# A change to a kernel

A Trainium2 kernel in raw Bass. Each change is traced through the code before it is run; then its result is given, and at the end why.

## The inputs

From the reference program:

~~~python
kernel_name = 'mk_gnn_resnorm_d4_gnn_r8_89de73'
~~~

The reference program's inputs, by name, type and shape:

~~~text
x: float32 [12500, 64]
src: int32 [200000]
dst: int32 [200000]
edge_type_33: int32 [200000]
edge_weight1: float32 [200000, 1]
L0_gnn_relation_emb: float32 [32, 64]
L1_gnn_msg_W: float32 [2, 64, 129]
L1_gnn_msg_b: float32 [2, 64]
L1_gnn_gru_Wih: float32 [2, 192, 64]
L1_gnn_gru_bih: float32 [2, 192]
L1_gnn_gru_Whh: float32 [2, 192, 64]
L1_gnn_gru_bhh: float32 [2, 192]
L2_gnn_W1_l: float32 [64, 16]
L2_gnn_b1: float32 [16]
L2_gnn_W1_r: float32 [64, 16]
L2_gnn_W2_l: float32 [16, 64]
L2_gnn_b2: float32 [64]
L2_gnn_W2_r: float32 [16, 64]
L3_gnn_W1_l: float32 [128, 64]
L3_gnn_b1: float32 [128]
L3_gnn_W1_r: float32 [128, 64]
L3_gnn_W2_l: float32 [64, 128]
L3_gnn_b2: float32 [64]
L3_gnn_W2_r: float32 [64, 128]
~~~

## The kernel

This version passes the check below. Parts that the changes do not touch are left out, as marked.

~~~python
import concourse.bass as bass
from concourse import mybir
from contextlib import ExitStack
FP32 = mybir.dt.float32
BF16 = mybir.dt.bfloat16
I32 = mybir.dt.int32
I16 = mybir.dt.int16
ALU = mybir.AluOpType
ACT = mybir.ActivationFunctionType
AX = mybir.AxisListType
P = 128
D = 64
N = 12500
NB = -(-N // P)
LAST = N - (NB - 1) * P
E = 200000
EP, EC = 125, E // 125
# ... lines 18 to 23 stand in the diff
ITERS = GROUPS // 2
W = D + 2
TW = 100
C_EE, C_NE, C_A, C_PP = 96, 97, 98, 99
RW = D + 2
CH = 5
HC = 40
NCH = HC // CH
GITERS = EC // HC // 2
KB = 7
# ... lines 34 to 42 left out
def build(nc, a, out):
    ctx = ExitStack()
    with ctx:
        def sb(name, shape, dt=FP32):
            return ctx.enter_context(nc.sbuf_tensor(name, shape, dt))
# ... lines 48 to 70 stand in the diff
        ident = sb("ident", [P, P])
# ... lines 72 to 82 stand in the diff
        w_cnt = flat_rel[0:D + 3, 6 * P:7 * P].rearrange("p (t c) -> p t c", t=2)
# ... lines 84 to 89 left out
        flat_rows = rows[:, :, :, :].rearrange("p a b c -> p (a b c)")
# ... lines 91 to 93 left out
        hist = flat_hot.bitcast(BF16)[0:EP, 0:2 * HC * NB].rearrange("p (h c b) -> p h c b", h=2, b=NB)
        flat_tab = tab[:, :, :].rearrange("p a b -> p (a b)")
        edges_in = acc[:, :, :].rearrange("p a b -> p (a b)").bitcast(I32)[0:EP, 0:4 * EC].rearrange("p (k c) -> p k c", k=4)
        later = flat_hot.bitcast(BF16)[0:EP, 2 * HC * NB:4 * HC * NB].rearrange("p (h c b) -> p h c b", h=2, b=NB)
        stage = flat_rows.bitcast(I32)[:, 0:2 * HC * 4].rearrange("p (h c k) -> p h c k", h=2, k=4)
# ... lines 99 to 105 left out
        bucket = flat_rows[:, 4000:4000 + 6 * NB].rearrange("p (k b) -> p k b", b=NB)
        bucket_i = flat_rows.bitcast(I32)[:, 4600:4600 + 2 * NB].rearrange("p (k b) -> p k b", b=NB)
# ... lines 108 to 115 stand in the diff
        rel_sq = flat_msg[:, 512:512 + 4 * D].rearrange("p (a b) -> p a b", b=D)
# ... lines 117 to 122 stand in the diff
            v = hot[:, at[0]:at[0] + KB * width].rearrange("p (b c) -> p b c", c=width)
            at[0] += KB * width
# ... lines 125 to 127 left out
        st_u = st_us[0]
        HB = NB // 2
# ... lines 130 to 139 stand in the diff
        arrived = sem("arrived")
# ... lines 141 to 145 left out
        rows_here = sem("rows_here")
        stores = sem("stores")
        cleared = sem("cleared")
# ... lines 149 to 162 stand in the diff
                for m in ("transposed", "sel_copied", "fetched", "fetch_copied", "asked", "answered", "coefficients", "mixed"):
# ... lines 164 to 167 left out
        block = ctx.enter_context(nc.Block())
        EPB = 5
        def over(v, w):
            return v.unsqueeze(2).to_broadcast([v.shape[0], v.shape[1], w])
# ... lines 172 to 174 left out
        def await_reg(eng, who, s, v):
            eng.wait_ge(s, v)
            eng.sem_inc(tick[who], 1)
# ... lines 178 to 192 left out
        def _(sp):
# ... lines 194 to 200 left out
            with sp.Fori(0, GROUPS) as g:
                for k in range(2):
                    sp.dma_start(pv[k][bass.ds(g, 1)].rearrange("a q t k -> (a q) t k"), fill).then_inc(filled, 16)
            sp.wait_ge(cleared, 2)
            sp.dma_start(relT[:, :], a["relT"]).then_inc(loads, 16)
            for j in range(4):
                sp.dma_start(relblk[R * j:R * j + R, j, 0:D], a["L0_gnn_relation_emb"]).then_inc(loads, 16)
            sp.dma_start(tab[:, 0:NB - 1, 0:D], a["x"][0:(NB - 1) * P, :].rearrange("(b p) d -> p b d", p=P)).then_inc(loads, 16)
            sp.dma_start(tab[0:LAST, NB - 1, 0:D], a["x"][(NB - 1) * P:N, :]).then_inc(loads, 16)
# ... lines 210 to 221 stand in the diff
                    for h in range(2):
                        await_reg(sp, "sp", rows_free, 2 * i + (m * FREE + h + 1))
                        sp.dma_start(pay[:, h, :, :],
                                     pv[k][bass.ds(2 * i + h, 1)].rearrange("a q t k -> (a q) t k")).then_inc(loaded[h], 16)
                sp.wait_ge(loaded[1], (m + 1) * LOADED)
                sp.wait_ge(loaded[0], (m + 1) * LOADED)
                meet(sp, BN[f"pass{m}"])
            def store_table(dst, srcv):
                nonlocal stored
                sp.dma_start(dst.rearrange("(b p) c -> p b c", p=P), srcv).then_inc(stores, 16)
                stored += 16
                sp.wait_ge(stores, stored)
# ... lines 234 to 259 left out
                sp.dma_start(b_c1[0:h, l:l + 1], a[names[4]]).then_inc(x_again, 16)
# ... lines 261 to 267 stand in the diff
            store_table(table_lin, y)
# ... lines 269 to 275 stand in the diff
                run_pass(4 + 2 * l, 1)
                sp.wait_ge(S["blk_back", 12 + l], NITERS)
                store_table(table_lin, big)
                meet(sp, BN[f"c{l}a"])
# ... lines 280 to 286 stand in the diff
                    sp.dma_start(out[0:(NB - 1) * P, :].rearrange("(b p) d -> p b d", p=P), xs[:, 0:NB - 1, :]).then_inc(stores, 16)
                    sp.dma_start(out[(NB - 1) * P:N, :], xs[0:LAST, NB - 1, :]).then_inc(stores, 16)
                    stored += 32
                    sp.wait_ge(stores, stored)
                    meet(sp, BN["c1b"])
        @block.gpsimd
        def _(pool):
            pool.wait_ge(filled, 2 * GROUPS * 16)
            for k in range(2):
                sent = S["sent", k]
                with pool.Fori(0, GITERS) as i:
                    for h in range(2):
                        await_reg(pool, "pool", S["staged", k], 2 * i + (h + 1))
# ... lines 300 to 316 left out
            def mix(m, g, h):
                hd, rl = head[h][:, :, 0:D], rel[h][:, :, 0:D]
# ... lines 319 to 355 left out
        def _(pe):
            def count(k, hot_, h, first):
                for c in range(NCH):
                    last = nc.tensor.matmul(ps_total[k][:, 0:CH * NB], ones_bf[0:EP, :],
                                            hot_[:, h, c * CH:c * CH + CH, :].rearrange("p c b -> p (c b)"),
                                            start=first and c == 0, stop=False, skip_group_check=True)
                last.then_inc(S["hist_counted", k], 1)
# ... lines 363 to 367 left out
            def rank(k, i, h):
                await_reg(pe, "pe", S["hot_ready", k], 2 * i + (h + 1))
                for c in range(NCH):
                    hot_c = hist[:, h, c * CH:c * CH + CH, :].rearrange("p c b -> p (c b)")
                    nc.tensor.matmul(place[0:EP, 0:CH * NB], before[0:EP, 0:EP], hot_c,
                                     start=False, stop=False, skip_group_check=True).then_inc(S["ranked", k], 1)
# ... lines 374 to 379 stand in the diff
                for j in range(KB):
                    last = nc.tensor.transpose((one, two)[j // 4][0:D, (j % 4) * P:(j % 4) * P + P], q_in[k][:, j, 0:D], ident[:, :])
                last.then_inc(S["q_transposed", k], 1)
                await_reg(pe, "pe", S["q_copied", k], i + 1)
                for j in range(KB):
                    last = nc.tensor.matmul(made[:, j * R:j * R + R], q_turned[k][0:D, j, :], relT[:, :], start=True, stop=True)
                last.then_inc(S["q_made", k], 1)
# ... lines 387 to 389 left out
            for h in range(2):
                pe.wait_ge(S["count_hot", 0], h + 1)
                count(0, hist, h, h == 0)
            with pe.Fori(0, GITERS - 1) as i:
                for h in range(2):
                    await_reg(pe, "pe", S["count_hot", 0], 2 * i + (h + 3))
                    count(0, hist, h, False)
# ... lines 397 to 438 stand in the diff
                    fetch(m, g, h, q - 1)
                fetch(m, g, h, QG - 1)
            def sum_group(m, g, h):
# ... lines 442 to 453 stand in the diff
                    fetch_group(m, 0, 0)
                    with pe.Fori(0, ITERS - 1) as i:
# ... lines 456 to 459 left out
                    fetch_group(m, GROUPS - 1, 1)
# ... lines 461 to 466 stand in the diff
                            await_reg(pe, "pe", S["gathered", m][h], (i + 1) * (G * 16))
                            sum_group(m, 2 * i + h, h)
                meet(pe, BN[f"pass{m}"])
            def gru(t):
                s = 10 + t
                def turn_blocks(step, h):
# ... lines 473 to 475 left out
                    for j in range(KB):
                        last = nc.tensor.transpose(bank[2 + j // 4][0:D + 3, (j % 4) * P:(j % 4) * P + P], st_xs[h][:, j, :], ident[:, :])
                    last.then_inc(S["blk_transposed", s], 1)
                def gates(step):
                    await_reg(pe, "pe", S["blk_copied", s], step + 1)
                    for j in range(KB):
                        o = bank[4 + j // 4][0:D, (j % 4) * P:(j % 4) * P + P]
                        nc.tensor.matmul(o, w_msg[:, t, :], st_uT[:, j, :], start=True, stop=False)
                        last = nc.tensor.matmul(o, w_cnt[:, t, :], st_xT[0:D + 3, j, :], start=False, stop=True)
                    last.then_inc(S["blk_mid", s], 1)
                    await_reg(pe, "pe", S["blk_mid_kept", s], step + 1)
                    for j in range(KB):
# ... lines 488 to 491 left out
                        last = nc.tensor.matmul(bk[:, o + P + D:o + 256], st_xT[0:D + 1, j, :], w_hh[:, t, P:3 * D], start=True, stop=True)
# ... lines 493 to 502 left out
            def conv(l):
                s = 12 + l
                with pe.Fori(0, NITERS) as i:
                    await_reg(pe, "pe", S["blk_staged", s], i + 1)
                    for j in range(KB):
                        last = nc.tensor.transpose(bank[j // 4][:, (j % 4) * P:(j % 4) * P + P], st_u[:, j, :], ident[:, :])
# ... lines 509 to 515 left out
                    for j in range(KB):
                        last = nc.tensor.matmul(bank[4 + j // 4][:, (j % 4) * P:(j % 4) * P + P], st_hT[:, j, :], w_c2[:, l, :],
# ... lines 518 to 539 left out
        def _(act):
            def norms(k):
# ... lines 542 to 546 left out
                nc.scalar.activation(stat[:, 2, :], stat[:, 1, :], ACT.Tanh).then_inc(S["norms_done", k], 1)
            def make_q(k):
                one, two, _ = ps_q[k]
# ... lines 550 to 554 left out
            def run_pass(m):
                if m >= 2:
                    meet(act, BN[f"pass{m}"])
                    return
# ... lines 559 to 572 stand in the diff
                        copy_fetch(q - 1)
# ... lines 574 to 678 left out
        def _(dve):
            V = nc.vector
            def tt(o, x, y_, op, last=True):
                r = V.tensor_tensor(o, x, y_, op)
                if last:
                    dve.drain()
                return r
            def ts(o, x, c1, op1, c2=None, op2=None):
                if op2 is None:
                    V.tensor_scalar(o, x, c1, None, op1)
                else:
                    V.tensor_scalar(o, x, c1, c2, op1, op2)
                dve.drain()
            def stt(o, x, c, y_, o1, o2):
                V.scalar_tensor_tensor(out=o, in0=x, scalar=c, in1=y_, op0=o1, op1=o2)
                dve.drain()
# ... lines 695 to 704 left out
            dve.drain().then_inc(cleared, 1)
# ... lines 706 to 715 stand in the diff
            V.tensor_scalar(notbefore[:, :], iota[:, :], stat[:, 0, 0:1], None, ALU.is_le)
            V.tensor_scalar(start_f.rearrange("p c b -> p (c b)")[:, 0:2 * HC], iota[:, 0:2 * HC], 0.0, float(TILES * P), ALU.mult, ALU.add)
# ... lines 718 to 720 left out
            V.tensor_scalar(tile_no, iota[:, 0:TPP], bucket[:, 0, 0:1], None, ALU.add)
            dve.drain()
# ... lines 723 to 729 stand in the diff
                V.tensor_copy(keyf[k], key_early)
                dve.drain()
            def starts(k):
                dve.wait_ge(S["hist_counted", k], 2 * GITERS)
# ... lines 734 to 736 left out
                ts(bucket[:, 2, :], bucket[:, 1, :], float(P - 1), ALU.add)
                V.tensor_copy(bucket_i[:, 0, :], bucket[:, 2, :])
# ... lines 739 to 745 stand in the diff
                dve.drain()
                tt(bucket[:, 5, :], bucket[:, 4, :], bucket[:, 2, :], ALU.subtract)
                ts(start_f[:, 0, :], bucket[:, 5, :], float(P), ALU.mult)
                for c in range(1, CH):
                    tt(start_f[:, c, :], start_f[:, c - 1, :], count_f[:, c - 1, :], ALU.add)
# ... lines 751 to 758 stand in the diff
                make_hist(k, hist, h, c0)
                dve.drain().then_inc(S["hot_ready", k], 1)
                await_reg(dve, "dve", S["sent", k][h], i * (HC * 16))
# ... lines 762 to 766 left out
                for c in range(NCH):
                    await_reg(dve, "dve", S["ranked", k], (2 * i + h) * NCH + (c + 1))
                    V.tensor_tensor(picked, bank[1][0:EP, 0:CH * NB].rearrange("p (c b) -> p c b", b=NB),
                                    hist[:, h, c * CH:c * CH + CH, :], ALU.mult).then_inc(S["rank_read", k], 1)
# ... lines 771 to 778 left out
                V.tensor_tensor(posi[:, 1, :], posi[:, 1, :], posi[:, 2, :], ALU.bitwise_or)
# ... lines 780 to 785 stand in the diff
                make_hist(0, hist, h, h * HC)
                dve.drain().then_inc(S["count_hot", 0], 1)
# ... lines 788 to 794 left out
            with dve.Fori(0, GITERS - 1) as i:
                for h in range(2):
                    await_reg(dve, "dve", S["hist_counted", 0], 2 * i + (h + 1))
# ... lines 798 to 811 left out
            def squares(v, o):
                tt(big, v, v, ALU.mult)
                rsum(o, big)
# ... lines 815 to 841 left out
            for h in range(2):
                dve.wait_ge(S["sent", 0][h], GITERS * HC * 16)
# ... lines 844 to 851 left out
                q_step(0, i - 1)
# ... lines 853 to 859 stand in the diff
            def answered(m, g, n):
# ... lines 861 to 865 left out
            def messages(m, g, h, between, meanwhile):
                t_, hd, rl, hot_ = rows[:, h, :, :], head[h], rel[h], type_hot[:, h, :, :]
# ... lines 868 to 1017 left out
                TT(EO[:, 1:4:2, :], EO[:, 1:4:2, :], both(U2), ADD)
# ... lines 1019 to 1065 stand in the diff
                        for h in range(2):
                            make_hot(m, i, h)
                            await_reg(dve, "dve", S["gathered", m][h], (i + 1) * (G * 16))
                            add_sums(m, 2 * i + h)
# ... lines 1070 to 1084 stand in the diff
                tt(v, v, over(stat[:, 2, :], D), ALU.subtract)
                squares(v, stat[:, 0, :])
                ts(stat[:, 0, :], stat[:, 0, :], 1.0 / D, ALU.mult, LN_EPS, ALU.add)
# ... lines 1088 to 1099 stand in the diff
            meet(dve, BN["hop0"])
            run_pass(1)
            V.memset(xs[64:128, NB - 1, :], 0.0)
            V.memset(flat_rel[:, 0:7 * P], 0.0)
# ... lines 1104 to 1113 stand in the diff
                s = 10 + t
# ... lines 1115 to 1120 left out
                def stage_blocks(step, h):
# ... lines 1122 to 1128 stand in the diff
                def finish(step, h):
                    bl, st_x = bass.ds(step * KB, KB), st_xs[h]
# ... lines 1131 to 1146 left out
                stage_blocks(NITERS - 1, 1)
# ... lines 1148 to 1165 stand in the diff
                    for b, w in ((0, 4), (4, KB - 4)):
                        v = bank[4 + b // 4][:, 0:w * P].rearrange("p (b c) -> p b c", c=P)
                        V.tensor_copy(big[:, bass.ds(i * KB + b, w), :], v[:, :, 0:D])
                        V.tensor_copy(y[:, bass.ds(i * KB + b, w), :], v[:, :, D:P])
# ... lines 1170 to 1183 stand in the diff
            gru(1)
            meet(dve, BN["gru1"])
            for l in range(2):
# ... lines 1187 to 1194 stand in the diff
def kernel(**inputs):
# ... lines 1196 to 1210 left out
    x["iota"] = _np.tile(_np.arange(P, dtype=_np.float32), (P, 1))
# ... lines 1212 to 1222 left out
~~~

## The check

Each version is built for the chip and then run in the instruction-level simulator with its race detector on. The run must end, and the outputs must be finite and agree with the reference within bounds. A version can fail by a data race, a semaphore race, a deadlock, NaN or inf, wrong values, a read of memory that it has not written, or a refusal by the build. The simulator fills memory that was never written with NaN and refuses most reads of bytes that still belong to an earlier tile. The race detector takes semaphore waits and drains, with what follows from them, as order. Queue order serves between TensorE's matmuls and transposes, except in the row-tile case below; on another engine it does not order a compute instruction's write after an earlier compute instruction's read, whatever the distance. It also counts as data races, when nothing orders them, two engines on one PSUM bank and 32-partition quadrant, reads included; two matmuls from different row tiles of one tiling mode into one bank and quadrant; and two Pool instructions in which different Q7 cores both read or both write the same 16 partitions, the cores being counted from each operand's start partition. A wait on an engine's compute instruction covers its earlier compute instructions. Most reads of SBUF or PSUM bytes last written under another tensor's name are refused, padding included.

## Change 1, to the kernel above

~~~diff
--- before.py
+++ after.py
@@ -18,6 +18,8 @@
 R = 32
 G = 32
 QG = G // 4
+HG = G // 2
+TURNS = QG + 2
 GROUPS = 52
 TILES = GROUPS * G
 assert TILES >= E // P + NB and GROUPS % 2 == 0
@@ -48,23 +50,23 @@
         def sem(name):
             return ctx.enter_context(nc.semaphore(name))
         payload = [nc.dram_tensor(f"payload_{k}", (TILES * P, 4), I32, kind="Internal").ap() for k in ("src", "dst")]
-        block_rows = [nc.dram_tensor(f"block_rows_{k}", (2, TILES), I16, kind="Internal").ap() for k in ("src", "dst")]
+        block_rows = [nc.dram_tensor(f"block_rows_{k}", (1, TILES), I16, kind="Internal").ap() for k in ("src", "dst")]
         table_hyp = nc.dram_tensor("table_hyp", (NB * P, TW), FP32, kind="Internal").ap()
         table_lin = nc.dram_tensor("table_lin", (NB * P, D), FP32, kind="Internal").ap()
-        xs = sb("xs", [P, NB, D])
-        acc = sb("acc", [P, NB, W])
+        x_room = sb("xs", [P, NB + 1, D])
+        xs = x_room[:, 0:NB, :]
+        acc = sb("acc", [P, NB + HG - 1, D])
         tab = sb("tab", [P, NB, TW])
         rows = sb("rows", [P, 2, G, TW])
         onehot = sb("onehot", [P, 2, G, P])
         head0 = sb("head0", [P, G, TW])
         rel0 = sb("rel0", [P, G, RW])
-        msg = sb("msg", [P, G, W])
+        msg = sb("msg", [P, G, D])
         type_hot = sb("type_hot", [P, 2, G, R])
         sel_t = sb("sel_t", [P, 2, 4 * P])
-        type_t = sb("type_t", [P, 2, P])
         pay = sb("pay", [P, 2, G, 4], I32)
         sc = sb("sc", [P, SLOTS, G])
-        rowoff = sb("rowoff", [1, 2, TILES], I16)
+        blocks = sb("blocks", [1, TILES], I16)
         degree = sb("degree", [P, NB, 2])
         stat = sb("stat", [P, 6, NB])
         iota = sb("iota", [P, P])
@@ -72,11 +74,13 @@
         before = sb("before", [P, P], BF16)
         notbefore = sb("notbefore", [P, P], BF16)
         ones_bf = sb("ones_bf", [P, P], BF16)
+        zeros_bf = sb("zeros_bf", [P, P], BF16)
         relT = sb("relT", [D, R])
         relblk = sb("relblk", [P, 4, RW])
-        flat_x = xs[:, :, :].rearrange("p b d -> p (b d)")
+        flat_x = x_room[:, :, :].rearrange("p b d -> p (b d)")
         head = [head0[:, :, :], flat_x[:, 0:G * TW].rearrange("p (t c) -> p t c", c=TW)]
         rel = [rel0[:, :, :], flat_x[:, G * TW:G * (TW + RW)].rearrange("p (t c) -> p t c", c=RW)]
+        type_t = flat_x[:, G * (TW + RW):G * (TW + RW) + QG * P].rearrange("p (q e) -> p q e", e=P)
         flat_rel = rel0[:, :, :].rearrange("p t c -> p (t c)")
         w_c1 = flat_rel[:, 0:2 * P].rearrange("p (l c) -> p l c", l=2)
         w_c2 = flat_rel[:, 2 * P:4 * P].rearrange("p (l c) -> p l c", l=2)
@@ -108,8 +112,7 @@
         TPP = TILES // P
         tile_no = flat_rows[:, 4800:4800 + TPP]
         tile_blk = flat_rows[:, 4820:4820 + TPP]
-        tile_off = [flat_rows.bitcast(I16)[:, 2 * (4840 + 20 * k):2 * (4840 + 20 * k) + 2 * TPP].rearrange("p (k t) -> p k t", k=2)
-                    for k in range(2)]
+        tile_off = [flat_rows.bitcast(I16)[:, 2 * (4840 + 20 * k):2 * (4840 + 20 * k) + TPP] for k in range(2)]
         tile_cmp = flat_rows[:, 4900:4900 + TPP * NB].rearrange("p (t b) -> p t b", b=NB)
         flat_msg = msg[:, :, :].rearrange("p a b -> p (a b)")
         fill = flat_msg.bitcast(I32)[:, 0:G * 4].rearrange("p (t k) -> p t k", k=4)
@@ -117,6 +120,7 @@
         early = head0[:, :, :].rearrange("p t c -> p (t c)")
         key_early = early.bitcast(I32)[0:EP, 0:EC]
         type_early = early.bitcast(BF16)[0:EP, 2 * EC:3 * EC]
+        key_hot = early.bitcast(BF16)[0:EP, 0:HC * P].rearrange("p (c n) -> p c n", n=P)
         none_early = early.bitcast(BF16)[0:EP, 3 * EC:4 * EC]
         hot = flat_hot
         def part(width, at=[0]):
@@ -130,10 +134,14 @@
         sq_early = flat_hot[:, 4000:4000 + HB * D].rearrange("p (b d) -> p b d", d=D)
         q_in = [flat_hot[:, 4000:4000 + KB * P].rearrange("p (b c) -> p b c", c=P), st_u]
         q_turned = [flat_hot[:, 5000:5000 + KB * P].rearrange("p (b c) -> p b c", c=P), st_uT]
-        bank = [ctx.enter_context(nc.psum_tensor(f"bank{i}", [P, 512], FP32)) for i in range(8)]
-        ps_sel, ps_rel, ps_head, ps_sum = bank[0:2], bank[2:4], bank[4:6], bank[6:8]
-        ps_type = [b[:, 3 * P:4 * P] for b in ps_sum]
-        ps_iota = bank[2][:, 3 * P:4 * P]
+        pair = [ctx.enter_context(nc.psum_tensor(f"pair{i}", [P, 1024], FP32)) for i in range(4)]
+        bank = [pair[i // 2][:, 512 * (i % 2):512 * (i % 2) + 512] for i in range(8)]
+        ps_sel, ps_rel, ps_head = bank[0], bank[2], bank[3]
+        ps_iota = bank[1][:, 0:P]
+        ps_weight = bank[0][:, 0:NB]
+        ps_half = [p[:, :] for p in pair[2:4]]
+        ps_sort_iota = bank[2][:, 3 * P:4 * P]
+        ps_degree = [bank[7][:, P * k:P * k + NB] for k in range(2)]
         ps_total = [bank[0], bank[3]]
         ps_q = [(bank[4], bank[5], bank[6]), (bank[0], bank[1], bank[2])]
         tick = {k: sem(f"tick_{k}") for k in ("sp", "pool", "dve", "act", "pe")}
@@ -149,14 +157,14 @@
         x_again = sem("x_again")
         S = {}
         for k in range(2):
-            for n in ("hist_counted", "count_hot", "start_ready", "ranked", "rank_read", "staged", "hot_ready"):
+            for n in ("hist_counted", "count_hot", "start_ready", "ranked", "rank_read", "staged", "hot_ready", "key_hot", "degree_read"):
                 S[n, k] = sem(f"{n}_{k}")
             S["sent", k] = [sem(f"sent_{k}_{h}") for h in range(2)]
             for n in ("norms_asked", "norms_done", "q_staged", "q_transposed", "q_copied", "q_made", "q_kept"):
                 S[n, k] = sem(f"{n}_{k}")
         loaded = [sem(f"loaded_{h}") for h in range(2)]
         hot_made, rows_free, accumulated, scattered = (sem(x) for x in ("hot_made", "rows_free", "accumulated", "scattered"))
-        LOADED, HOT, FREE, ADDED, SUMMED = ITERS * 16, GROUPS, GROUPS + 2, GROUPS * QG + 2, GROUPS * QG
+        LOADED, HOT, FREE, ADDED, SUMMED = ITERS * 16, GROUPS, GROUPS + 2, GROUPS * 2 + 2, GROUPS * 2
         for n in range(PASSES):
             S["gathered", n] = [sem(f"gathered_{n}_{h}") for h in range(2)]
             if n < 2:
@@ -210,12 +218,11 @@
             stored = 0
             for k in range(2):
                 sp.wait_ge(S["start_ready", k], 1)
-                sp.dma_start(block_rows[k].rearrange("k (p t) -> p k t", p=P), tile_off[k]).then_inc(stores, 16)
+                sp.dma_start(block_rows[k].rearrange("k (p t) -> (k p) t", p=P), tile_off[k]).then_inc(stores, 16)
                 stored += 16
             sp.wait_ge(stores, stored)
             def load_rowoff(k):
-                sp.dma_start(rowoff[0:1, :, :].rearrange("p k t -> p (k t)"),
-                             block_rows[k].rearrange("k t -> (k t)").unsqueeze(0)).then_inc(rows_here, 16)
+                sp.dma_start(blocks[0:1, :], block_rows[k]).then_inc(rows_here, 16)
                 sp.wait_ge(rows_here, 16 * (k + 1))
             def run_pass(m, k):
                 with sp.Fori(0, ITERS) as i:
@@ -261,7 +268,7 @@
             sp.dma_start(b_c2[:, 0, :], a["L2_gnn_b2"].partition_broadcast(P)).then_inc(x_again, 16)
             sp.dma_start(b_c2[:, 1, :], a["L3_gnn_b2"].partition_broadcast(P)).then_inc(x_again, 16)
             meet(sp, BN["hop1"])
-            store_table(table_lin, xs[:, :, :])
+            store_table(table_lin, xs)
             meet(sp, BN["tab2"])
             run_pass(2, 0)
             sp.wait_ge(S["blk_back", 10], NITERS + 1)
@@ -269,7 +276,7 @@
             meet(sp, BN["gru0"])
             run_pass(3, 0)
             sp.wait_ge(S["blk_back", 11], NITERS + 2)
-            store_table(table_lin, xs[:, :, :])
+            store_table(table_lin, xs)
             load_rowoff(1)
             meet(sp, BN["gru1"])
             for l in range(2):
@@ -280,7 +287,7 @@
                 run_pass(5 + 2 * l, 1)
                 if l == 0:
                     sp.wait_ge(S["blk_back", 12], NITERS + 1)
-                    store_table(table_lin, xs[:, :, :])
+                    store_table(table_lin, xs)
                     meet(sp, BN["c0b"])
                 else:
                     sp.wait_ge(S["blk_back", 13], NITERS + 1)
@@ -374,6 +381,12 @@
                     await_reg(pe, "pe", S["rank_read", k], (2 * i + h) * NCH + (c + 1))
                     nc.tensor.matmul(place[0:EP, 0:CH * NB], notbefore[0:EP, 0:EP], hot_c,
                                      start=False, stop=False, skip_group_check=True)
+            def degrees(k, i, h, first):
+                await_reg(pe, "pe", S["key_hot", k], 2 * i + (h + 1))
+                for c in range(HC):
+                    last = nc.tensor.matmul(ps_degree[k], key_hot[:, c, :], hist[:, h, c, :],
+                                            start=first and c == 0, stop=False, skip_group_check=True)
+                last.then_inc(S["degree_read", k], 1)
             def q_step(k, i):
                 one, two, made = ps_q[k]
                 await_reg(pe, "pe", S["q_staged", k], i + 1)
@@ -397,42 +410,58 @@
             place_from_start(0)
             for h in range(2):
                 rank(0, 0, h)
+                degrees(0, 0, h, h == 0)
                 pe.wait_ge(S["count_hot", 1], h + 1)
                 count(1, later, h, h == 0)
             with pe.Fori(1, GITERS) as i:
                 for h in range(2):
                     rank(0, i, h)
+                    degrees(0, i, h, False)
                     await_reg(pe, "pe", S["count_hot", 1], 2 * i + (h + 1))
                     count(1, later, h, False)
             place_from_start(1)
             for h in range(2):
                 rank(1, 0, h)
+                degrees(1, 0, h, h == 0)
             with pe.Fori(1, NITERS + 1) as i:
                 for h in range(2):
                     rank(1, i, h)
+                    degrees(1, i, h, False)
                 q_step(0, i - 1)
             with pe.Fori(NITERS + 1, GITERS) as i:
                 for h in range(2):
                     rank(1, i, h)
+                    degrees(1, i, h, False)
             regs = [pe.alloc_register(f"head_block_{j}") for j in range(4)]
+            sum_regs = [pe.alloc_register(f"sum_block_{j}") for j in range(HG)]
+            def turn_types(m, g, h, c):
+                if c:
+                    await_reg(pe, "pe", S["sel_copied", m], g * TURNS + c)
+                for j in range(4):
+                    q = 4 * c + j
+                    last = nc.tensor.transpose(ps_sel[:, j * P:j * P + P],
+                                               type_hot[:, h, 4 * q:4 * q + 4, :].rearrange("p a b -> p (a b)"), ident[:, :])
+                last.then_inc(S["transposed", m], 1)
             def turn(m, g, h, q):
+                await_reg(pe, "pe", S["sel_copied", m], g * TURNS + (q + 2))
                 for j in range(4):
-                    nc.tensor.transpose(ps_sel[q % 2][:, j * P:j * P + P], onehot[:, h, 4 * q + j, :], ident[:, :])
-                nc.tensor.transpose(ps_type[q % 2], type_hot[:, h, 4 * q:4 * q + 4, :].rearrange("p a b -> p (a b)"),
-                                    ident[:, :]).then_inc(S["transposed", m], 1)
+                    last = nc.tensor.transpose(ps_sel[:, j * P:j * P + P], onehot[:, h, 4 * q + j, :], ident[:, :])
+                last.then_inc(S["transposed", m], 1)
             def fetch(m, g, h, q):
-                pe.load(regs, rowoff[0:1, 1, bass.ds(g * G + 4 * q, 4)])
-                await_reg(pe, "pe", S["fetch_copied", m], g * QG + (q + 1))
-                await_reg(pe, "pe", S["sel_copied", m], g * QG + (q + 1))
+                pe.load(regs, blocks[0:1, bass.ds(g * G + 4 * q, 4)])
+                await_reg(pe, "pe", S["fetch_copied", m], g * QG + (q + 2))
+                await_reg(pe, "pe", S["sel_copied", m], g * TURNS + (q + 3))
                 for j in range(4):
-                    b = pe.snap(regs[j], min_val=0, max_val=(NB - 1) * TW)
-                    nc.tensor.matmul(ps_head[q % 2][:, j * TW:j * TW + TW], sel_t[:, q % 2, j * P:j * P + P],
-                                     flat_tab[:, bass.ds(b, TW)], start=True, stop=True)
-                nc.tensor.matmul(ps_rel[q % 2][:, 0:4 * RW], type_t[:, q % 2, :],
+                    b = pe.snap(regs[j], min_val=0, max_val=NB - 1)
+                    nc.tensor.matmul(ps_head[:, j * TW:j * TW + TW], sel_t[:, q % 2, j * P:j * P + P],
+                                     flat_tab[:, bass.ds(b * TW, TW)], start=True, stop=True)
+                nc.tensor.matmul(ps_rel[:, 0:4 * RW], type_t[:, q, :],
                                  relblk[:, :, :].rearrange("p a b -> p (a b)"),
                                  start=True, stop=True).then_inc(S["fetched", m], 1)
             def fetch_group(m, g, h):
                 await_reg(pe, "pe", hot_made, g + (m * HOT + 1))
+                for c in range(2):
+                    turn_types(m, g, h, c)
                 turn(m, g, h, 0)
                 for q in range(1, QG):
                     turn(m, g, h, q)
@@ -442,12 +471,26 @@
                 hyp = m < 2
                 if hyp:
                     await_reg(pe, "pe", S["answered", m], 5 * g + 5)
-                for q in range(QG):
-                    await_reg(pe, "pe", accumulated, g * QG + (m * ADDED + q + 1))
-                    for j in range(4):
-                        t = 4 * q + j
-                        mv = head[h][:, t, 0:W] if hyp else rows[:, h, t, 0:W]
-                        last = nc.tensor.matmul(ps_sum[q % 2][:, j * W:j * W + W], onehot[:, h, t, :], mv, start=True, stop=True)
+                for u in range(2):
+                    sums = ps_half[u]
+                    await_reg(pe, "pe", accumulated, 2 * g + (m * ADDED + u + 1))
+                    for c in range(2):
+                        nc.tensor.matmul(sums[:, 512 * c:512 * c + 512], zeros_bf[0:1, :],
+                                         ones_bf[0:1, :].unsqueeze(1).to_broadcast([1, 4, P]), start=True, stop=False,
+                                         skip_group_check=True)
+                    pe.load(sum_regs, blocks[0:1, bass.ds(g * G + HG * u, HG)])
+                    first = pe.snap(sum_regs[0], min_val=0, max_val=NB - 1)
+                    for j in range(HG):
+                        t = HG * u + j
+                        mv = head[h][:, t, 0:D] if hyp else rows[:, h, t, 0:D]
+                        block_ = pe.snap(sum_regs[j], min_val=0, max_val=NB - 1)
+                        at = nc.s_assert_within((block_ - first) * D, 0, (HG - 1) * D, skip_runtime_bounds_check_because=
+                                                "each block has a tile, so the blocks of tiles in a row differ by one at most")
+                        last = nc.tensor.matmul(sums[:, bass.ds(at, D)], onehot[:, h, t, :], mv, start=False, stop=False,
+                                                skip_group_check=True)
+                        if m == 2:
+                            nc.tensor.matmul(ps_weight[:, bass.ds(block_, 1)], onehot[:, h, t, :], rows[:, h, t, D:D + 1],
+                                             start=False, stop=False, skip_group_check=True)
                     last.then_inc(scattered, 1)
             def run_pass(m):
                 if m < 2:
@@ -461,6 +504,8 @@
                     sum_group(m, GROUPS - 2, 0)
                     sum_group(m, GROUPS - 1, 1)
                 else:
+                    if m == 2:
+                        nc.tensor.matmul(ps_weight, zeros_bf[0:1, :], ones_bf[0:1, 0:NB], start=True, stop=False, skip_group_check=True)
                     with pe.Fori(0, ITERS) as i:
                         for h in range(2):
                             await_reg(pe, "pe", hot_made, 2 * i + (m * HOT + h + 1))
@@ -559,14 +604,19 @@
                 act.sem_inc(S["fetch_copied", m], 2)
                 def steps(g, h):
                     def copy_sel(q):
-                        await_reg(act, "act", S["transposed", m], g * QG + (q + 1))
-                        nc.scalar.copy(sel_t[:, q % 2, :], ps_sel[q % 2][:, :])
-                        nc.scalar.copy(type_t[:, q % 2, :], ps_type[q % 2]).then_inc(S["sel_copied", m], 1)
+                        await_reg(act, "act", S["transposed", m], g * TURNS + (q + 3))
+                        nc.scalar.copy(sel_t[:, q % 2, :], ps_sel[:, :]).then_inc(S["sel_copied", m], 1)
+                    def copy_types(c):
+                        await_reg(act, "act", S["transposed", m], g * TURNS + (c + 1))
+                        nc.scalar.copy(type_t[:, 4 * c:4 * c + 4, :], ps_sel[:, :].rearrange("p (q e) -> p q e", e=P)
+                                       ).then_inc(S["sel_copied", m], 1)
                     def copy_fetch(q):
                         await_reg(act, "act", S["fetched", m], g * QG + (q + 1))
-                        nc.scalar.copy(head[h][:, 4 * q:4 * q + 4, :].rearrange("p a b -> p (a b)"), ps_head[q % 2][:, 0:4 * TW])
+                        nc.scalar.copy(head[h][:, 4 * q:4 * q + 4, :].rearrange("p a b -> p (a b)"), ps_head[:, 0:4 * TW])
                         nc.scalar.copy(rel[h][:, 4 * q:4 * q + 4, :].rearrange("p a b -> p (a b)"),
-                                       ps_rel[q % 2][:, 0:4 * RW]).then_inc(S["fetch_copied", m], 1)
+                                       ps_rel[:, 0:4 * RW]).then_inc(S["fetch_copied", m], 1)
+                    copy_types(0)
+                    copy_types(1)
                     copy_sel(0)
                     for q in range(1, QG):
                         copy_sel(q)
@@ -706,10 +756,11 @@
             V.memset(relblk[:], 0.0)
             V.memset(tab[64:128, NB - 1, 0:D], 0.0)
             V.memset(ones_bf[:, :], 1.0)
+            V.memset(zeros_bf[:, :], 0.0)
             V.memset(stage, 0)
             dve.drain().then_inc(cleared, 1)
             dve.wait_ge(consts_here, 32)
-            V.tensor_copy(ps_iota, iota[:, :])
+            V.tensor_copy(ps_sort_iota, iota[:, :])
             tt(start_f.rearrange("p c b -> p (c b)")[:, 0:P], ident[:, :], iota[:, :], ALU.mult)
             rsum(stat[:, 0, 0:1], start_f.rearrange("p c b -> p (c b)")[:, 0:P])
             V.tensor_scalar(before[:, :], iota[:, :], stat[:, 0, 0:1], None, ALU.is_gt)
@@ -723,7 +774,7 @@
             V.tensor_copy(stat[:, 5, 0:TPP], tile_no)
             def make_hist(k, hot_, h, c0):
                 V.tensor_tensor(hot_[:, h, :, :], over(keyf[k][:, bass.ds(c0, HC)], NB),
-                                ps_iota[0:EP, 0:NB].unsqueeze(1).to_broadcast([EP, HC, NB]), ALU.is_equal)
+                                ps_sort_iota[0:EP, 0:NB].unsqueeze(1).to_broadcast([EP, HC, NB]), ALU.is_equal)
             def make_key(k):
                 V.tensor_scalar(key_early, edges_in[:, k, :], 7, None, ALU.arith_shift_right)
                 dve.drain()
@@ -739,7 +790,7 @@
                 dve.drain()
                 V.tensor_scalar(bucket_i[:, 1, :], bucket_i[:, 0, :], 7, None, ALU.arith_shift_right)
                 dve.drain()
-                V.tensor_copy(bucket[:, 2, :], bucket_i[:, 1, :])
+                V.tensor_scalar(bucket[:, 2, :], bucket_i[:, 1, :], 1, None, ALU.max)
                 V.memset(bucket[:, 3, :], 1.0)
                 dve.drain()
                 V.tensor_tensor_scan(bucket[:, 4, :], bucket[:, 3, :], bucket[:, 2, :], 0.0, ALU.mult, ALU.add)
@@ -751,8 +802,7 @@
                 tt(tile_cmp, over(stat[:, 5, 0:TPP], NB), bucket[:, 4, :].unsqueeze(1).to_broadcast([P, TPP, NB]), ALU.is_ge)
                 rsum(tile_blk, tile_cmp)
                 ts(tile_blk, tile_blk, float(NB - 1), ALU.min)
-                V.tensor_scalar(tile_off[k][:, 0, :], tile_blk, float(W), None, ALU.mult)
-                V.tensor_scalar(tile_off[k][:, 1, :], tile_blk, float(TW), None, ALU.mult)
+                V.tensor_copy(tile_off[k], tile_blk)
                 dve.drain().then_inc(S["start_ready", k], 1)
             def rank(k, i, h):
                 c0 = i * (2 * HC) + h * HC
@@ -780,6 +830,10 @@
                 dve.drain()
                 V.tensor_tensor(addr[0:EP, h, :], posi[:, 1, :], posi[:, 3, :], ALU.bitwise_or)
                 dve.drain().then_inc(S["staged", k], 1)
+                await_reg(dve, "dve", S["degree_read", k], 2 * i + h)
+                V.tensor_tensor(key_hot, over(stage[0:EP, h, :, 1], P),
+                                ps_sort_iota[0:EP, :].unsqueeze(1).to_broadcast([EP, HC, P]), ALU.is_equal)
+                dve.drain().then_inc(S["key_hot", k], 1)
             dve.wait_ge(src_here, 16)
             make_key(0)
             for h in range(2):
@@ -853,7 +907,11 @@
             with dve.Fori(NITERS + 1, GITERS) as i:
                 for h in range(2):
                     rank(1, i, h)
-            regs = [dve.alloc_register(f"sum_block_{j}") for j in range(16)]
+            for k in range(2):
+                dve.wait_ge(S["degree_read", k], 2 * GITERS)
+            V.tensor_copy(degree[:, :, 0], ps_degree[0])
+            V.tensor_copy(stat[:, 5, :], ps_degree[1])
+            reg = dve.alloc_register("sum_block")
             flat_acc = acc[:, :, :].rearrange("p a b -> p (a b)")
             def ask(m):
                 dve.drain().then_inc(S["asked", m], 1)
@@ -1019,47 +1077,48 @@
                 dve.drain().then_inc(S["coefficients", m], 1)
                 TT(hd[:, :, 0:D], hd[:, :, 0:D], over(EO[:, 0, :], D), MUL)
                 TT(t_[:, :, 0:D], t_[:, :, 0:D], over(EO[:, 1, :], D), MUL)
-                V.memset(hd[:, :, D:D + 1], 1.0)
-                V.tensor_copy(hd[:, :, D + 1], pay[:, h, :, 3].bitcast(FP32))
                 level()
                 TT(hd[:, :, 0:D], hd[:, :, 0:D], t_[:, :, 0:D], ADD)
                 dve.drain().then_inc(rows_free, 1)
             def make_hot(m, i, h):
                 await_reg(dve, "dve", loaded[h], 16 * i + (m * LOADED + 16))
                 V.tensor_tensor(onehot[:, h, :, :], over(pay[:, h, :, 1], P),
-                                iota[:, :].unsqueeze(1).to_broadcast([P, G, P]), ALU.is_equal)
+                                ps_iota.unsqueeze(1).to_broadcast([P, G, P]), ALU.is_equal)
                 if m < 2:
                     V.tensor_tensor(type_hot[:, h, :, :], over(pay[:, h, :, 2], R),
-                                    iota[:, 1:R + 1].unsqueeze(1).to_broadcast([P, G, R]), ALU.is_equal)
+                                    ps_iota[:, 1:R + 1].unsqueeze(1).to_broadcast([P, G, R]), ALU.is_equal)
+                if m == 2:
+                    V.tensor_copy(rows[:, h, :, D], pay[:, h, :, 3].bitcast(FP32))
                 dve.drain().then_inc(hot_made, 1)
+            def add_half(m, g, u):
+                dve.load(reg, blocks[0:1, bass.ds(g * G + HG * u, 1)])
+                await_reg(dve, "dve", scattered, 2 * g + (m * SUMMED + u + 1))
+                at = bass.ds(dve.snap(reg, min_val=0, max_val=NB - 1) * D, HG * D)
+                V.tensor_tensor(flat_acc[:, at], flat_acc[:, at], ps_half[u], ALU.add)
+                dve.drain().then_inc(accumulated, 1)
             def add_sums(m, g):
-                for q in range(QG):
-                    if q % 4 == 0:
-                        dve.load(regs, rowoff[0:1, 0, bass.ds(g * G + 4 * q, 16)])
-                    await_reg(dve, "dve", scattered, g * QG + (m * SUMMED + q + 1))
-                    for j in range(4):
-                        b = dve.snap(regs[4 * (q % 4) + j], min_val=0, max_val=(NB - 1) * W)
-                        V.tensor_tensor(flat_acc[:, bass.ds(b, W)], flat_acc[:, bass.ds(b, W)],
-                                        ps_sum[q % 2][:, j * W:j * W + W], ALU.add)
-                        if j < 3:
-                            dve.drain()
-                    dve.drain().then_inc(accumulated, 1)
+                for u in range(2):
+                    add_half(m, g, u)
             def hyp_group(m, i, h, between, meanwhile):
                 await_reg(dve, "dve", S["gathered", m][h], (i + 1) * (G * 16))
                 await_reg(dve, "dve", S["fetch_copied", m], (2 * i + h) * QG + (QG + 2))
                 messages(m, 2 * i + h, h, between, meanwhile)
             def run_pass(m):
+                V.tensor_copy(ps_iota, iota[:, :])
                 V.memset(acc[:, :, :], 0.0)
                 dve.drain()
                 dve.sem_inc(rows_free, 2)
                 dve.sem_inc(accumulated, 2)
                 if m < 2:
                     make_hot(m, 0, 0)
+                    def turnover(i, h):
+                        add_half(m, 2 * i + h, 1)
+                        make_hot(m, i + 1, h)
                     hyp_group(m, 0, 0, lambda: None, lambda: make_hot(m, 0, 1))
                     with dve.Fori(0, ITERS - 1) as i:
-                        hyp_group(m, i, 1, lambda: add_sums(m, 2 * i), lambda: make_hot(m, i + 1, 0))
-                        hyp_group(m, i + 1, 0, lambda: add_sums(m, 2 * i + 1), lambda: make_hot(m, i + 1, 1))
-                    hyp_group(m, ITERS - 1, 1, lambda: add_sums(m, GROUPS - 2), lambda: None)
+                        hyp_group(m, i, 1, lambda: add_half(m, 2 * i, 0), lambda: turnover(i, 0))
+                        hyp_group(m, i + 1, 0, lambda: add_half(m, 2 * i + 1, 0), lambda: turnover(i, 1))
+                    hyp_group(m, ITERS - 1, 1, lambda: add_half(m, GROUPS - 2, 0), lambda: add_half(m, GROUPS - 2, 1))
                     add_sums(m, GROUPS - 1)
                 else:
                     with dve.Fori(0, ITERS) as i:
@@ -1070,15 +1129,15 @@
                             dve.sem_inc(rows_free, 1)
                 meet(dve, BN[f"pass{m}"])
             def hop(k, n0):
-                ts(stat[:, 2, :], acc[:, :, D], 1.0, ALU.max)
+                ts(stat[:, 2, :], degree[:, :, 0], 1.0, ALU.max)
                 recip(stat[:, 2, :], stat[:, 2, :])
-                tt(acc[:, :, 0:D], acc[:, :, 0:D], over(stat[:, 2, :], D), ALU.mult)
-                squares(acc[:, :, 0:D], stat[:, 0, :])
+                tt(acc[:, 0:NB, :], acc[:, 0:NB, :], over(stat[:, 2, :], D), ALU.mult)
+                squares(acc[:, 0:NB, :], stat[:, 0, :])
                 dve.drain().then_inc(S["norms_asked", k], 1)
                 dve.wait_ge(S["norms_done", k], n0)
                 ts(stat[:, 1, :], stat[:, 1, :], 1e-12, ALU.max)
                 recip(stat[:, 2, :], stat[:, 1, :])
-                tt(acc[:, :, 0:D], acc[:, :, 0:D], over(stat[:, 2, :], D), ALU.mult)
+                tt(acc[:, 0:NB, :], acc[:, 0:NB, :], over(stat[:, 2, :], D), ALU.mult)
             def layernorm(v, ask_s, done_s, done_n):
                 rsum(stat[:, 2, :], v)
                 ts(stat[:, 2, :], stat[:, 2, :], 1.0 / D, ALU.mult)
@@ -1088,12 +1147,11 @@
                 dve.drain().then_inc(ask_s, 1)
                 dve.wait_ge(done_s, done_n)
                 recip(stat[:, 1, :], stat[:, 1, :])
-                tt(xs[:, :, :], v, over(stat[:, 1, :], D), ALU.mult)
+                tt(xs, v, over(stat[:, 1, :], D), ALU.mult)
             meet(dve, BN["prep0"])
             run_pass(0)
-            V.tensor_copy(degree[:, :, :], acc[:, :, D:W])
             hop(0, 3)
-            V.tensor_copy(tab[:, :, 0:D], acc[:, :, 0:D])
+            V.tensor_copy(tab[:, :, 0:D], acc[:, 0:NB, :])
             dve.drain()
             prepare(1, squares)
             make_q(1)
@@ -1104,10 +1162,9 @@
             dve.drain().then_inc(cleared, 1)
             hop(1, 3)
             dve.wait_ge(x_again, 28 * 16)
-            stt(acc[:, :, 0:D], tab[:, :, 0:D], 0.5, acc[:, :, 0:D], ALU.mult, ALU.add)
-            stt(acc[:, :, 0:D], xs[:, :, :], 1.25, acc[:, :, 0:D], ALU.mult, ALU.add)
-            layernorm(acc[:, :, 0:D], S["norms_asked", 1], S["norms_done", 1], 4)
-            V.memset(rows[:, :, :, D:W], 1.0)
+            stt(acc[:, 0:NB, :], tab[:, :, 0:D], 0.5, acc[:, 0:NB, :], ALU.mult, ALU.add)
+            stt(acc[:, 0:NB, :], xs, 1.25, acc[:, 0:NB, :], ALU.mult, ALU.add)
+            layernorm(acc[:, 0:NB, :], S["norms_asked", 1], S["norms_done", 1], 4)
             meet(dve, BN["hop1"])
             meet(dve, BN["tab2"])
             def gru(t):
@@ -1122,7 +1179,7 @@
                     bl, st_x, st_n = bass.ds(step * KB, KB), st_xs[h], st_us[h]
                     V.tensor_copy(st_x[:, :, 0:D], xin[:, bl, :])
                     V.tensor_copy(st_x[:, :, D + 1:D + 3], degree[:, bl, :])
-                    V.tensor_copy(st_n[:, :, 0:D], acc[:, bl, 0:D])
+                    V.tensor_copy(st_n[:, :, 0:D], acc[:, bl, :])
                     dve.drain()
                     V.tensor_tensor(st_n[:, :, D:P], st_x[:, :, 0:D], st_x[:, :, D + 1:D + 2].to_broadcast([P, KB, D]), ALU.mult)
                     dve.drain().then_inc(S["blk_staged", s], 1)
@@ -1148,18 +1205,17 @@
                 finish(NITERS - 2, 0)
                 finish(NITERS - 1, 1)
                 if t == 1:
-                    tt(y, y, xs[:, :, :], ALU.add)
+                    tt(y, y, xs, ALU.add)
                     layernorm(y, S["blk_act2", s], S["blk_act", s], 2 * NITERS + 1)
                     dve.drain().then_inc(S["blk_back", s], 1)
-                V.memset(rows[:, :, :, D:W], 1.0)
             def conv_a(l):
                 s = 12 + l
-                ts(stat[:, 4, :], acc[:, :, D], 1.0, ALU.max)
+                ts(stat[:, 4, :], stat[:, 5, :], 1.0, ALU.max)
                 recip(stat[:, 4, :], stat[:, 4, :])
-                tt(acc[:, :, 0:D], acc[:, :, 0:D], over(stat[:, 4, :], D), ALU.mult)
+                tt(acc[:, 0:NB, :], acc[:, 0:NB, :], over(stat[:, 4, :], D), ALU.mult)
                 with dve.Fori(0, NITERS) as i:
                     bl = bass.ds(i * KB, KB)
-                    V.tensor_copy(st_u[:, :, 0:D], acc[:, bl, 0:D])
+                    V.tensor_copy(st_u[:, :, 0:D], acc[:, bl, :])
                     V.tensor_copy(st_u[:, :, D:P], xs[:, bl, :])
                     dve.drain().then_inc(S["blk_staged", s], 1)
                     await_reg(dve, "dve", S["blk_made", s], i + 1)
@@ -1170,14 +1226,14 @@
                     dve.drain().then_inc(S["blk_back", s], 1)
             def conv_b(l):
                 s = 12 + l
-                tt(acc[:, :, 0:D], acc[:, :, 0:D], over(stat[:, 4, :], D), ALU.mult)
-                tt(y, y, acc[:, :, 0:D], ALU.add)
+                tt(acc[:, 0:NB, :], acc[:, 0:NB, :], over(stat[:, 4, :], D), ALU.mult)
+                tt(y, y, acc[:, 0:NB, :], ALU.add)
                 tt(y, y, b_c2[:, l, :].unsqueeze(1).to_broadcast([P, NB, D]), ALU.add)
-                tt(y, y, xs[:, :, :], ALU.add)
+                tt(y, y, xs, ALU.add)
                 layernorm(y, S["blk_act2", s], S["blk_act", s], 1)
                 dve.drain().then_inc(S["blk_back", s], 1)
-                V.memset(rows[:, :, :, D:W], 1.0)
             run_pass(2)
+            V.tensor_copy(degree[:, :, 1], ps_weight)
             gru(0)
             meet(dve, BN["gru0"])
             run_pass(3)
@@ -1187,8 +1243,6 @@
                 run_pass(4 + 2 * l)
                 conv_a(l)
                 meet(dve, BN[f"c{l}a"])
-                V.memset(rows[:, :, :, D:W], 1.0)
-                dve.drain()
                 run_pass(5 + 2 * l)
                 conv_b(l)
                 meet(dve, BN[f"c{l}b"])
~~~

### Trace

1. Hunks in order.
- Constants: HG=16, TURNS=10.
- Buffers: `block_rows` becomes one row; `xs` becomes a view of `x_room` [P,99,64]; `acc` is [P,113,64]; `msg` is narrower; `type_t` moves into `flat_x`; `blocks` replaces `rowoff`; `zeros_bf` is new.
- `tile_off` is one row; `key_hot` aliases `head0`.
- PSUM becomes four two-bank pairs. `ps_sel` is bank 0, `ps_iota` bank 1, `ps_rel` 2, `ps_head` 3, `ps_half` pairs 2 and 3, `ps_degree` bank 7, `ps_weight` bank 0.
- Semaphores `key_hot` and `degree_read` are new; ADDED=106, SUMMED=104.
- SP: `blocks` load, `xs` views.
- PE: `degrees`, `turn_types`, `turn`, `fetch`, `sum_group`, weight sums.
- ACT: `copy_types`, single-buffer copies.
- DVE: one-hot keys, at least one tile per block, `degree` from PSUM, `add_half`, `turnover`, `ps_iota` per pass, slices, removed memsets.

2. Space, in bytes per partition: `xs` +256, `acc` (7232-6468)*4=+3056, `msg` -256, `type_t` -1024, `rowoff` to `blocks` -3328, `zeros_bf` +256. The sum is -1040. PSUM is 4*4096 = 16 KiB, all eight banks. `type_t` spans 32*166=5312 to 5312+1024=6336, and `x_room` holds 99*64=6336. It fits exactly.

3. `key_hot` covers 5120 bf16, words 0 to 2559 of `head0`, over `key_early` and `type_early`. Is either still needed during `rank`? `make_key` copies to `keyf[k]`, and `later` needs `keyf[1]` from the first `rank(0)` trips on. The lines that read `type_early` are left out; the printed lines show no later reader.

4. Degrees. Can DVE overwrite `hist[h]` or `key_hot` while PE reads? `rank(k,i,h)` ends with `await_reg(... S["degree_read", k], 2 * i + h)`.
- i=0,h=0 waits for 0. i=0,h=1 waits for 1, so the degrees of (0,0) are done before `key_hot` is rewritten and before `hist[0]` is remade at i=1.
- i=1,h=0 waits for 2, which frees `hist[1]`.
- Last trip i=19,h=1 waits for 39.
- At the change to k=1, the wait is for 0 on another semaphore. The `ranked[1]` waits in `rank(1,0,0)` stand after `degrees(0,19,1)` on PE and cover it, both for `key_hot` and for `hist[1]`.
- PE posts 2*20=40 per k; the final wait is `2 * GITERS`=40.

5. Bank 7 holds both counts. `start=first and c == 0` for k=1 clears the bits of the whole bank. Are the k=0 sums lost? The Trainium skill's PSUM page says that only the bits are cleared and the data stays; no k=0 matmul follows. The counts survive. `q_step(0)` uses banks 4 to 6, so bank 7 meets no other engine before DVE's copies behind the final `degree_read` wait.

6. `ps_iota` in bank 1. Before pass 0, PE's last `notbefore` matmul into bank 1 precedes the last `degrees`, which DVE has waited for. Before pass 1, `q_step(1)` has ended through `q_made`. In a pass PE and ACT use banks 0, 2, 3 and 4 to 7, so `make_hot` reads bank 1 alone. It has one PSUM input, which is legal. Sorting uses `ps_sort_iota` in bank 2, which PE does not touch until later.

7. Single-buffer turn. PE, g=0: types c=0 (no wait), c=1 waits 1, `turn(0)` waits 2, `turn(1)` 3, `fetch(0)` waits sel 3 and fetch 2 (ACT's initial `sem_inc` by 2), `turn(2)` 4, `fetch(1)` sel 4 and fetch 3.
- ACT: types wait for transposed 1 and 2, `copy_sel(0)` 3, `copy_sel(1)` 4, `copy_fetch(0)` fetched 1. Every wait is fed by an earlier issue, so no cycle forms.
- Last: `fetch(7)` waits sel_copied 10, so g=1's c=0 without a wait finds bank 0 copied.
- `sel_t[0]` is rewritten by `copy_sel(2)` after transposed 5, which stands behind `fetch(0)`. `type_t` of the next group is likewise behind `fetch(7)`.

8. Half sums. Does offset `(block_ - first) * D` stay in 0..960? `ALU.max` with 1 gives every block a tile, so cumulative ends rise strictly and a tile step moves at most one block; 15 steps give 960. Each 64-column slice stays in one 512-column bank. Tile need: at most 200000/128+98=1660.5, TILES=1664. DVE adds 1024 columns from first*64; first=97 ends at 113*64=7232, the size of `acc`.
- The two zero matmuls with `start=True` set every bit to a zero sum, then fp32 matmuls add. Their K=1 uses row tile 0; the later full-height ones are another tiling mode, so the row-tile race does not arise. The moving operand [1,4,128] has 512 elements for 512 outputs.

9. Counts for `accumulated`: the start adds 2; g=0 waits 1, 2; g=1 waits 3, 4; one pass adds 2+104=106=ADDED. `scattered`: 2g+u+1, last 104=SUMMED. DVE adds pair 2 while PE writes pair 3. In `turnover`, `add_half(...,1)` waits for the whole group's matmuls before `make_hot` rewrites `onehot[h]`. The order of `between` and `meanwhile` inside `messages` is left out; the old code needed `between` first for the same rewrite of `onehot`.

10. Pass 2 weights. `rows[:, h, :, D]` is written after `loaded` and drained before `hot_made`; PE waits for `hot_made`. The rewrite two groups later follows `add_sums`, which waited for PE. `ps_weight` is zeroed with start and summed at `block_`; bank 0 has no other user in pass 2. Of the old columns D:W the sums now read none and the weight matmuls read only column D, which `make_hot` writes, so the removed memsets leave no reader.

11. After pass 2: `V.tensor_copy(degree[:, :, 1], ps_weight)` without a drain, then `gru(0)`. `stage_blocks` reads `degree[:, bl, :]` after one other copy. The VectorE page says a same-engine read after a write is not safe without order. Does something drain between? The lines after `s = 10 + t` (1115 to 1120) and those that first call `stage_blocks` are left out. They also set the ones column `D` of `st_xs`, or something before them does, and that setup may drain. The printed lines neither show a drain nor show the calls adjacent, so this stays open.

12. `degree[:, :, 0]` and `stat[:, 5, :]` are copied before `meet(dve, BN["prep0"])`, and `run_pass` drains before `hop` reads. `stat[:, 5]` held tile numbers, last used in `starts(1)`; printed code writes rows 0, 1, 2 and 4 afterwards.

13. Weighing: semaphore counts, banks, bounds and the aliases that can be seen all close. The open risk is the undrained `degree[:, :, 1]` copy of step 11, a data race if the unseen setup of `gru` has no drain; next is `key_hot` over `type_early`. The riskiest visible new access, `sums[:, bass.ds(at, D)]`, is closed by `bucket_i[:, 1, :], 1, None, ALU.max`. The forecast leans narrowly to a pass, with a race as the main alternative.

Verdict before the run: it passes the check (chance of passing: 57 in 100).

### Result

The version passed the check. It also gave the right result on a Trainium2 chip.

## Why change 1 passed

A near version failed with a data race:

~~~text
PsumBankConflict: PSUM bank conflict (core 0): Activation READ(pair1) and the earlier PE WRITE(pair1) both use PSUM bank 2, partitions 0-31, and nothing orders them: the earlier instruction is PE instruction #5333 and engine Activation is only synchronized with PE instructions through #5328.
Prior Instruction I-4317 :  PE Matmult out=[dt.float32@pair1_set:[[1024, 128], [1, 264]]] in=[dt.float32@relblk_set:[[264, 128], [1, 264]], dt.float32@type_t_set:[[256, 128], [1, 128]]] start_tensor_calc=True stop_tensor_calc=True tile_size=(128, 128) tile_position=(0, 0)  update:S[fetched_0]++1
[cut]
~~~

From that version to this one (the hunks that bear on the fault; 9 others are left out):

~~~diff
--- before.py
+++ after.py
@@ -20,4 +20,5 @@
 QG = G // 4
 HG = G // 2
+TURNS = QG + 2
 GROUPS = 52
 TILES = GROUPS * G
@@ -77,7 +78,8 @@
         relT = sb("relT", [D, R])
         relblk = sb("relblk", [P, 4, RW])
-        flat_x = xs[:, :, :].rearrange("p b d -> p (b d)")
+        flat_x = x_room[:, :, :].rearrange("p b d -> p (b d)")
         head = [head0[:, :, :], flat_x[:, 0:G * TW].rearrange("p (t c) -> p t c", c=TW)]
         rel = [rel0[:, :, :], flat_x[:, G * TW:G * (TW + RW)].rearrange("p (t c) -> p t c", c=RW)]
+        type_t = flat_x[:, G * (TW + RW):G * (TW + RW) + QG * P].rearrange("p (q e) -> p q e", e=P)
         flat_rel = rel0[:, :, :].rearrange("p t c -> p (t c)")
         w_c1 = flat_rel[:, 0:2 * P].rearrange("p (l c) -> p l c", l=2)
@@ -136,7 +138,6 @@
         bank = [pair[i // 2][:, 512 * (i % 2):512 * (i % 2) + 512] for i in range(8)]
         ps_sel, ps_rel, ps_head = bank[0], bank[2], bank[3]
-        ps_type = ps_rel[:, 4 * RW:4 * RW + P]
         ps_iota = bank[1][:, 0:P]
-        ps_weight = bank[1][:, P:P + NB]
+        ps_weight = bank[0][:, 0:NB]
         ps_half = [p[:, :] for p in pair[2:4]]
         ps_sort_iota = bank[2][:, 3 * P:4 * P]
@@ -434,24 +435,32 @@
             regs = [pe.alloc_register(f"head_block_{j}") for j in range(4)]
             sum_regs = [pe.alloc_register(f"sum_block_{j}") for j in range(HG)]
+            def turn_types(m, g, h, c):
+                if c:
+                    await_reg(pe, "pe", S["sel_copied", m], g * TURNS + c)
+                for j in range(4):
+                    q = 4 * c + j
+                    last = nc.tensor.transpose(ps_sel[:, j * P:j * P + P],
+                                               type_hot[:, h, 4 * q:4 * q + 4, :].rearrange("p a b -> p (a b)"), ident[:, :])
+                last.then_inc(S["transposed", m], 1)
             def turn(m, g, h, q):
-                if q:
-                    await_reg(pe, "pe", S["sel_copied", m], g * QG + q)
+                await_reg(pe, "pe", S["sel_copied", m], g * TURNS + (q + 2))
                 for j in range(4):
-                    nc.tensor.transpose(ps_sel[:, j * P:j * P + P], onehot[:, h, 4 * q + j, :], ident[:, :])
-                nc.tensor.transpose(ps_type, type_hot[:, h, 4 * q:4 * q + 4, :].rearrange("p a b -> p (a b)"),
-                                    ident[:, :]).then_inc(S["transposed", m], 1)
+                    last = nc.tensor.transpose(ps_sel[:, j * P:j * P + P], onehot[:, h, 4 * q + j, :], ident[:, :])
+                last.then_inc(S["transposed", m], 1)
             def fetch(m, g, h, q):
                 pe.load(regs, blocks[0:1, bass.ds(g * G + 4 * q, 4)])
                 await_reg(pe, "pe", S["fetch_copied", m], g * QG + (q + 2))
-                await_reg(pe, "pe", S["sel_copied", m], g * QG + (q + 1))
+                await_reg(pe, "pe", S["sel_copied", m], g * TURNS + (q + 3))
                 for j in range(4):
                     b = pe.snap(regs[j], min_val=0, max_val=NB - 1)
                     nc.tensor.matmul(ps_head[:, j * TW:j * TW + TW], sel_t[:, q % 2, j * P:j * P + P],
                                      flat_tab[:, bass.ds(b * TW, TW)], start=True, stop=True)
-                nc.tensor.matmul(ps_rel[:, 0:4 * RW], type_t[:, q % 2, :],
+                nc.tensor.matmul(ps_rel[:, 0:4 * RW], type_t[:, q, :],
                                  relblk[:, :, :].rearrange("p a b -> p (a b)"),
                                  start=True, stop=True).then_inc(S["fetched", m], 1)
             def fetch_group(m, g, h):
                 await_reg(pe, "pe", hot_made, g + (m * HOT + 1))
+                for c in range(2):
+                    turn_types(m, g, h, c)
                 turn(m, g, h, 0)
                 for q in range(1, QG):
@@ -596,7 +605,10 @@
                 def steps(g, h):
                     def copy_sel(q):
-                        await_reg(act, "act", S["transposed", m], g * QG + (q + 1))
-                        nc.scalar.copy(sel_t[:, q % 2, :], ps_sel[:, :])
-                        nc.scalar.copy(type_t[:, q % 2, :], ps_type).then_inc(S["sel_copied", m], 1)
+                        await_reg(act, "act", S["transposed", m], g * TURNS + (q + 3))
+                        nc.scalar.copy(sel_t[:, q % 2, :], ps_sel[:, :]).then_inc(S["sel_copied", m], 1)
+                    def copy_types(c):
+                        await_reg(act, "act", S["transposed", m], g * TURNS + (c + 1))
+                        nc.scalar.copy(type_t[:, 4 * c:4 * c + 4, :], ps_sel[:, :].rearrange("p (q e) -> p q e", e=P)
+                                       ).then_inc(S["sel_copied", m], 1)
                     def copy_fetch(q):
                         await_reg(act, "act", S["fetched", m], g * QG + (q + 1))
@@ -604,4 +616,6 @@
                         nc.scalar.copy(rel[h][:, 4 * q:4 * q + 4, :].rearrange("p a b -> p (a b)"),
                                        ps_rel[:, 0:4 * RW]).then_inc(S["fetch_copied", m], 1)
+                    copy_types(0)
+                    copy_types(1)
                     copy_sel(0)
                     for q in range(1, QG):
~~~

The easiest place to break was one PSUM bank serving both the type transposes and the relation fetch.

The near version had `ps_type = ps_rel[:, 4 * RW:4 * RW + P]`, so both lay in bank 2. PE ran turn(1), then fetch(0). That fetch waited for `fetch_copied` and for sel_copied of q=0 only, so its matmul into `ps_rel` could run while ACT's `nc.scalar.copy(type_t[:, q % 2, :], ps_type)` for q=1 read the same bank.

The message prints PE's half: a 264-column write with `relblk` and `type_t`, posting `fetched_0`. ACT knew PE through #5328 and the write was #5333. Five matmuls make one fetch, so #5328 fits the type transpose of the preceding turn. The ACT instruction is not printed; the `ps_type` copy is likely.

Here the types go through bank 0 (`turn_types`, `copy_types`) before `turn(0)`, into eight kept slots of `type_t`. Bank 2 is written in a pass only by fetch and read only by copy_fetch. `S["fetch_copied", m], g * QG + (q + 2)` and `fetched` order the two both ways.

The deciding rule, in the PSUM page and the message: two engines on one bank and quadrant need order, whichever columns they touch. `ps_weight` also left bank 1, where `make_hot` reads `ps_iota`; whether the near version also conflicted there, its message does not show.

The trace in hindsight. The forecast was right. Steps 6 and 7 carried it: bank 1 read by DVE alone, bank 0 handed over by `sel_copied`, fetch held by `fetch_copied`. Bank 2, where the near version broke, was covered only through those counts; the order of PE and ACT on it was never asked about by name.

Step 11 rested on left-out lines; the result shows that the checker found order for the `degree[:, :, 1]` copy. Step 3 rested on unseen readers and did not list `none_early`, which `key_hot` also overlaps in bf16 elements 4800 to 5119; the right values settle that for this run. Step 9's order of `between` and `meanwhile` was a guess that the simulator did not contradict; step 8's claim that different tiling modes escape the row-tile race follows the check's wording.

To carry over. When PSUM buffers are merged to free banks, list for each bank every engine that reads or writes it in the same phase, and check that a wait orders each cross-engine pair even where their columns are disjoint.
